# A change to a kernel

A Trainium2 kernel in raw Bass. Each change is traced through the code before it is run; then its result is given, and at the end why.

## The inputs

From the reference program:

~~~python
kernel_name = 'mk_gps_d1_gnn_r8_c70a28'
~~~

The reference program's inputs, by name, type and shape:

~~~text
x: float32 [3750, 256]
src: int32 [60000]
dst: int32 [60000]
edge_type_8: int32 [60000]
L0_gnn_conv_weights: float32 [8, 4, 256, 64]
L0_gnn_attn_l: float32 [8, 4, 64]
L0_gnn_attn_r: float32 [8, 4, 64]
L0_gnn_h_bias: float32 [256]
L0_mix_Wq: float32 [256, 256]
L0_mix_Wk: float32 [256, 256]
L0_mix_Wv: float32 [256, 256]
L0_mix_Wm: float32 [256, 256]
L0_mix_W1: float32 [512, 512]
L0_mix_W2: float32 [512, 256]
L0_mix_g1: float32 [256]
L0_mix_b1: float32 [256]
L0_mix_g2: float32 [256]
L0_mix_b2: float32 [256]
L0_ffn_router_w: float32 [8, 256]
L0_ffn_w1: float32 [8, 256, 256]
L0_ffn_b1: float32 [8, 256]
L0_ffn_w2: float32 [8, 256, 256]
L0_ffn_b2: float32 [8, 256]
~~~

## The kernel

This version passes the check below. Parts that the changes do not touch are left out, as marked.

~~~python
from contextlib import ExitStack
import concourse.bass as bass
from concourse import mybir
ALU = mybir.AluOpType
ACT = mybir.ActivationFunctionType
AX = mybir.AxisListType.X
F32 = mybir.dt.float32
I32 = mybir.dt.int32
ds = bass.ds
N, D, R, H, E = 3750, 256, 8, 4, 60000
HD = D // H
RF = R * D
TN = 125
NT = N // TN
SJ = 3
SN = SJ * TN
NS = N // SN
GE, GJ = 512, 4
NG = -(-E // GE)
EP = NG * GE
EC = EP // 128
NSTEP = NG + NT - 1
NX = 8
KC = D // 128
AH = 32
LN_EPS, ATT_EPS = 1e-5, 1e-6
BIG = 1e38
# ... lines 28 to 34 stand in the diff
    def __call__(self, ins):
        ins.then_inc(self.sem, 1)
        self.count += 1
        return ins
    def wait(self):
        hold(self.eng, self.sem, self.base + self.count)
    def loop(self, trip, per):
        self.per, self.outer = per, self.count
        self.base, self.count = trip * per + self.count, 0
    def close(self, trips):
        assert self.count == self.per, (self.count, self.per)
        self.base, self.count = 0, self.outer + trips * self.per
def hold(eng, sem, value):
    eng.wait_ge(sem, value)
# ... lines 49 to 55 stand in the diff
        def sem(name):
            return ctx.enter_context(nc.semaphore(name))
        psum = ctx.enter_context(nc.psum_tensor("psum", [128, 8, 512], F32))
        bank = [psum[:, i, :] for i in range(8)]
        node_sum = sb("node_sum", [TN, NT, D])
# ... lines 61 to 66 stand in the diff
        arena_f = sb("arena_f", [128, 2 * RF])
# ... lines 68 to 73 stand in the diff
        wkv = sb("wkv", [128, KC, 2 * D])
        w1_s = sb("w1_s", [128, 4, 2 * D])
        w2_s = sb("w2_s", [128, 4, D])
        w_lr = sb("w_lr", [128, KC, 2 * R * H])
        rw_s = sb("rw_s", [NX, D])
        rwT = sb("rwT", [128, KC, NX])
        colv = sb("colv", [128, 2 * KC])
        hb_b2 = sb("hb_b2", [TN, 2, D])
        g2_b = sb("g2_b", [TN, D])
        mb1_s = sb("mb1_s", [128, NX, KC])
        mb2_s = sb("mb2_s", [NX, D])
        ident = sb("ident", [128, 128])
        mask = sb("mask", [128, 128])
        zeros = sb("zeros", [128, 132])
        stats = sb("stats", [TN, NT, 6])
        mv = sb("mv", [TN, NT, 2])
        rstd = sb("rstd", [TN, NT, 1])
        xs = sb("xs", [TN, 2, D])
# ... lines 92 to 112 stand in the diff
        kv_m = sb("kv_m", [128, KC, 128])
# ... lines 114 to 120 stand in the diff
        st2 = sb("st2", [TN, SJ, 6])
        mv2 = sb("mv2", [TN, SJ, 2])
        sd2 = sb("sd2", [TN, SJ, 1])
        last_i = sb("last_i", [NG, 1], I32)
        last_f = sb("last_f", [NG, 2])
        thr = sb("thr", [NG, NT - 1])
        path_cmp = sb("path_cmp", [NG, 2, NSTEP])
        ones = sb("ones", [128, 128])
        path_f = sb("path_f", [128, 3, NSTEP])
        path_i = sb("path_i", [1, 2, NSTEP + 1], I32)
        rec_b = sb("rec_b", [128, U, GJ, 2 + H])
        dst_rel = sb("dst_rel", [128, U, GJ])
        iota_n = sb("iota_n", [128, 128])
        eps_t = sb("eps_t", [128, 1])
        tmp_t = sb("tmp_t", [TN, 2, NT])
        lg_s = sb("lg_s", [TN, 4, SJ, NX])
        rt = sb("rt", [TN, 4, SJ])
        top = sb("top", [TN, SJ, 8])
        top_i = sb("top_i", [TN, SJ, 8], mybir.dt.uint32)
        top_f = sb("top_f", [TN, SJ, 8])
# ... lines 141 to 147 stand in the diff
        rec_in = [s["rec_in0"], s["rec_in1"], s["rec_in2"]]
        row_in = [s["row_in0"], s["row_in1"], s["row_in2"]]
        gath = [s["gath0"], s["gath1"]]
        x_v = x.rearrange("(t p) d -> p t d", p=TN)
        out_v = out.rearrange("(t p) d -> p t d", p=TN)
# ... lines 153 to 159 stand in the diff
                [bank[6][0:TN, 0:D], bank[6][0:TN, D:2 * D], bank[7][0:TN, 0:D]]]
        bias_at = [bank[6][0:TN, 0:D], bank[6][0:TN, D:2 * D], bank[5][0:TN, D:2 * D]]
        WTS = 16 * 15
        def bcast(v, parts):
            return v.rearrange("(a n) -> a n", a=1).broadcast_to([parts, v.shape[0]])
# ... lines 165 to 179 stand in the diff
                sp.dma_start(wkv[:, :, n * D:(n + 1) * D], w.rearrange("(c p) n -> p c n", p=128)).then_inc(s["wts"], 16)
            sp.dma_start(w1_s[:, :, :], W1.rearrange("(c p) n -> p c n", p=128)).then_inc(s["wts"], 16)
            sp.dma_start(w2_s[:, :, :], W2.rearrange("(c p) n -> p c n", p=128)).then_inc(s["wts"], 16)
            sp.dma_start(rw_s[:, :], router).then_inc(s["wts"], 16)
            sp.dma_start(hb_b2[:, 0, :], bcast(h_bias, TN)).then_inc(s["wts"], 16)
            sp.dma_start(hb_b2[:, 1, :], bcast(b2, TN)).then_inc(s["wts"], 16)
            sp.dma_start(g2_b[:, :], bcast(g2, TN)).then_inc(s["wts"], 16)
            with nc.allow_non_contiguous_dma(reason="vectors laid out by feature on the partitions"):
                sp.dma_start(last_i[:, :], dst_ext[1:1 + EP].rearrange("(g k) -> g k", g=NG)[:, GE - 1:GE]).then_inc(s["last"], 16)
                for n, v in ((0, g1), (1, b1)):
                    sp.dma_start(colv[:, n * KC:(n + 1) * KC], v.rearrange("(c p) -> p c", p=128)).then_inc(s["wts"], 16)
                sp.dma_start(mb1_s[:, :, :].rearrange("p e c -> p (e c)"),
                             mb1.rearrange("e (c p) -> p (e c)", p=128)).then_inc(s["wts"], 16)
# ... lines 193 to 200 stand in the diff
            sp.sem_inc(s["stored"], 2)
            with sp.Fori(0, NT // 2) as i:
                for u in range(2):
                    t = 2 * i + u
                    hold(sp, s["f_act"], t + 2)
                    hold(sp, s["f_dve"], t + 2)
                    sp.dma_start(feat_v[:, ds(t, 1), :].rearrange("p t w -> p (t w)"), feat_s[:, u, :]).then_inc(s["f_out"], 16)
# ... lines 208 to 213 stand in the diff
            sp.wait_ge(s["rec_out"], 16)
            sp.wait_ge(s["path_r"], 1)
            with sp.Fori(0, NSTEP // U) as i:
                for u in range(U):
                    hold(sp, s["oh"], U * i + u + 1)
                    g = sp.value_load(path_i[0:1, 0, ds(U * i + u, 1)], min_val=0, max_val=NG - 1)
                    sp.dma_start(rec_b[:, u].rearrange("p j w -> p (j w)"), rec_g[ds(g, 1)].rearrange("g q w -> (g q) w")).then_inc(rec_in[u], 16)
            with sp.Fori(0, NS) as k:
                hold(sp, s["acc"], NX * k + NX + 2)
                sp.dma_start(out_v[:, ds(k * SJ, SJ), :], node_sum[:, ds(k * SJ, SJ), :]).then_inc(s["outd"], 16)
            sp.wait_ge(s["outd"], 16 * NS)
        @block.gpsimd
        def _(pool):
            link = Link(pool, s["pool"])
            link(pool.memset(ident[:, :], 0.0))
            link(pool.memset(ones[:, :], 1.0))
            link(pool.memset(zeros[:, :], 0.0))
# ... lines 231 to 266 stand in the diff
                take(1, 2 * GC * i + GC, i + 1)
            link.close(turns - 1)
            ask(1, (2 * turns - 1) * GC)
            take(0, (2 * turns - 2) * GC, turns)
            take(1, (2 * turns - 1) * GC, turns)
            pool.drain().then_inc(s["gath_use"], 1)
            pool.wait_ge(s["f_out"], 16 * NT)
            with pool.Fori(0, NSTEP // U) as i:
                for u in range(U):
                    hold(pool, rec_in[u], 16 * i + 16)
                    hold(pool, s["slot"], U * i + u + 1)
                    for j in range(GJ):
                        pool.indirect_dma_start(out=ring[:, u, j, 0:D], out_offset=None, in_=feat_rows,
                                                in_offset=bass.IndirectOffsetOnAxis(ap=rec_b[:, u, j, 0:1].bitcast(I32), axis=0),
                                                ).then_inc(row_in[u], 16)
        @block.scalar
        def _(act):
# ... lines 284 to 289 stand in the diff
                    t = 2 * i + u
                    hold(act, s["tp"], t + 3)
# ... lines 292 to 294 left out
                    act.activation(xnT[:, :, ds(t * TN, TN)], v, ACT.Copy).then_inc(s["lr_x"], 1)
            act.wait_ge(s["lr_x"], NT + 2)
            act.wait_ge(s["lr"], NT + 2)
            act.sem_inc(s["vt"], 2)
            act.sem_inc(s["f_act"], 1)
            with act.Fori(0, NT // 2) as i:
                for u in range(2):
                    t = 2 * i + u
                    hold(act, s["f_pe"], t + 1)
                    act.activation(xt[:, u], xnT[:, :, ds(t * TN, TN)], ACT.Copy).then_inc(s["f_xt"], 1)
                    hold(act, s["mk"], t + 1)
                    act.activation(ek[:, u, :], mk[:, u, :], ACT.Exp).then_inc(s["ek"], 1)
                    hold(act, s["kt"], t + 3)
                    hold(act, s["kvm"], t + 1)
                    act.activation(vt[:, u, :, 0:128], bank[4 + u][0:TN, D:2 * D].rearrange("p (c n) -> p c n", c=KC),
                                   ACT.Copy).then_inc(s["vt"], 1)
                    hold(act, s["f_pe01"], t + 1)
                    hold(act, s["stored"], t + 1)
# ... lines 313 to 318 stand in the diff
                act.activation(qt[:, 1], qt[:, 0], ACT.Exp).then_inc(s["q_ex"], 1)
                hold(act, s["ms_var"], k + 1)
                act.activation(sd2[:, :, 0], mv2[:, :, 1], ACT.Sqrt, bias=eps_t[0:TN, :]).then_inc(s["ms_sd"], 1)
                hold(act, s["tpm"], k + 1)
                for c in range(KC):
                    act.activation(msT[:, c, :], bank[6 + c][:, 0:SN], ACT.Identity, scale=colv[:, c:c + 1],
                                   bias=colv[:, KC + c:KC + c + 1]).then_inc(s["msT"], 1)
                hold(act, s["h1"], k + 1)
                act.activation(hT[:, :, :], psum[:, 0:4, 0:SN], ACT.Relu).then_inc(s["h_act"], 1)
# ... lines 328 to 330 left out
            act.activation(logits, run_max[:, :, :], ACT.Exp).then_inc(s["a_ex"], 1)
            act.sem_inc(s["hid"], 2)
            with act.Fori(0, NS) as k:
# ... lines 334 to 336 left out
                act.activation(msT[:, :, :], psum[:, 0:2, 0:SN], ACT.Copy).then_inc(s["x2T"], 1)
                hold(act, s["lg_x"], k + 1)
                act.activation(lg_s[:, 1], lg_s[:, 0], ACT.Exp).then_inc(s["lg_ex"], 1)
                for e in range(NX):
                    hold(act, s["up"], NX * k + e + 1)
                    hold(act, s["down"], NX * k + e + 1)
                    h0 = (e % 2) * KC
                    for c in range(KC):
                        ins = act.activation(hT[:, h0 + c, :], bank[h0 + c][:, 0:SN], ACT.Gelu, bias=mb1_s[:, e, c:c + 1])
                    ins.then_inc(s["hid"], 1)
        @block.vector
        def _(dve):
            link = Link(dve, s["dve"])
            def layer_stats():
                link.wait()
# ... lines 352 to 367 stand in the diff
            link.wait()
            link(dve.tensor_scalar(thr[:, :], thr[:, :], last_f[:, 1:2], None, ALU.is_le))
            link.wait()
            link(dve.tensor_reduce(last_f[:, 1:2], thr[:, :], AX, ALU.add))
            link.wait()
            link(dve.tensor_tensor(last_f[:, 1:2], last_f[:, 1:2], last_f[:, 0:1], ALU.add))
            link.wait()
            dve.tensor_scalar(path_cmp[:, 1, :], path_cmp[:, 0, :], last_f[:, 1:2], None, ALU.is_ge).then_inc(s["path_c"], 1)
            dve.wait_ge(s["rw_tp"], 1)
            dve.tensor_copy(rwT[:, :, :], bank[7][:, 0:KC * NX].rearrange("p (c n) -> p c n", c=KC)).then_inc(s["rw_ev"], 1)
            dve.wait_ge(s["path_p"], 1)
            link(dve.tensor_copy(path_f[:, 1, :], bank[6][:, 0:NSTEP]))
            link.wait()
            link(dve.tensor_tensor(path_f[:, 2, :], path_f[:, 0, :], path_f[:, 1, :], ALU.subtract))
            link(dve.tensor_copy(path_i[0:1, 0, 0:NSTEP], path_f[0:1, 1, :]))
            link(dve.memset(path_i[0:1, 1, :], 0))
            link.wait()
            link(dve.tensor_copy(path_i[0:1, 1, 1:NSTEP + 1], path_f[0:1, 2, :]))
            link.wait()
# ... lines 387 to 395 stand in the diff
                    if c < KC - 1:
                        link(ins)
                        link.wait()
                ins.then_inc(s["wlr"], 1)
            dve.wait_ge(s["x"], 16)
            with dve.Fori(0, NT // 2) as i:
                link.loop(i, 2)
                for u in range(2):
                    link(dve.bn_stats(stats[:, ds(2 * i + u, 1), :].rearrange("p t w -> p (t w)"),
                                      node_sum[:, ds(2 * i + u, 1), :].rearrange("p t w -> p (t w)")))
            link.close(NT // 2)
            link.wait()
            link(dve.tensor_tensor(mv[:, :, 0], stats[:, :, 1], stats[:, :, 4], ALU.add))
            link(dve.tensor_tensor(tmp_t[:, 0, :], stats[:, :, 1], stats[:, :, 4], ALU.subtract))
            link(dve.tensor_tensor(tmp_t[:, 1, :], stats[:, :, 2], stats[:, :, 5], ALU.add))
            link.wait()
            link(dve.tensor_scalar(mv[:, :, 0], mv[:, :, 0], 0.5, None, ALU.mult))
# ... lines 413 to 415 left out
            dve.scalar_tensor_tensor(out=mv[:, :, 1], in0=tmp_t[:, 0, :], scalar=0.25, in1=tmp_t[:, 1, :],
                                     op0=ALU.mult, op1=ALU.add).then_inc(s["stats"], 1)
            dve.wait_ge(s["wts"], WTS)
            link(dve.tensor_tensor(hb_b2[:, 0, :], hb_b2[:, 0, :], hb_b2[:, 1, :], ALU.add))
            dve.wait_ge(s["std"], 1)
            link(dve.reciprocal(rstd[:, :, 0], rstd[:, :, 0]))
            link.wait()
            with dve.Fori(0, NT // 2) as i:
                link.loop(i, 4)
                for u in range(2):
                    t = 2 * i + u
                    row = node_sum[:, ds(t, 1), :].rearrange("p t w -> p (t w)")
# ... lines 428 to 447 stand in the diff
                    hold(dve, s["kvm"], t + 1)
                    dve.scalar_tensor_tensor(out=kt[:, u, :], in0=k_ps, scalar=0.0, in1=ek[:, u, :],
                                             op0=ALU.max, op1=ALU.add).then_inc(s["kt"], 1)
                    hold(dve, s["f_pe"], t + 3)
# ... lines 452 to 457 stand in the diff
                                              in1=mask[:, :], op0=ALU.mult, op1=ALU.mult))
                link(dve.tensor_scalar(ks_m[:, c, :], mask[:, :], bank[6 + c][:, 128:129], None, ALU.mult))
            link.wait()
            dve.sem_inc(s["kv_ready"], 1)
            dve.sem_inc(s["h2_done"], 1)
            with dve.Fori(0, NS) as k:
                link.loop(k, 17)
                hold(dve, s["q"], k + 1)
                q_ps = psum[:, 0:2, 0:SN]
                dve.tensor_scalar(qt[:, 0], q_ps, 0.0, None, ALU.min).then_inc(s["q_mn"], 1)
                hold(dve, s["q_ex"], k + 1)
                dve.scalar_tensor_tensor(out=qt[:, 2], in0=q_ps, scalar=0.0, in1=qt[:, 1],
                                         op0=ALU.max, op1=ALU.add).then_inc(s["q_t"], 1)
# ... lines 471 to 475 left out
                dve.scalar_tensor_tensor(out=msgT[:, :, :], in0=psum[:, 2:4, 0:SN], scalar=float(N), in1=msgT[:, :, :],
                                         op0=ALU.mult, op1=ALU.mult).then_inc(s["msg"], 1)
# ... lines 478 to 480 left out
                layer_stats().then_inc(s["ms_var"], 1)
# ... lines 482 to 494 left out
                for j in range(SJ):
                    link(dve.tensor_scalar(ms[:, j, :], bank[4 + j][0:TN, 0:D], mv2[:, j, 0:1], sd2[:, j, :], ALU.subtract, ALU.mult))
                link.wait()
                dve.sem_inc(s["h2_done"], 1)
                for j in range(SJ):
                    link(dve.tensor_tensor(ms[:, j, :], ms[:, j, :], g2_b[:, :], ALU.mult))
                link.wait()
# ... lines 502 to 507 stand in the diff
                return ap[:, ::-1] if back else ap
            for back in range(2):
                marks = end_run if back else new_run
                for again in range(2):
                    for h in range(H):
                        src = run_max[:, :, h] if back or again else logits[:, :, h]
                        link(dve.tensor_tensor_scan(flip(run_max[:, :, h], back), flip(marks[:, :], back), flip(src, back),
                                                    cin[:, h:h + 1] if again else -BIG, ALU.add, ALU.max))
# ... lines 516 to 525 left out
                    dve.sem_inc(s["a_tail"], 1)
# ... lines 527 to 532 left out
                    dve.sem_inc(s["a_row"], 1)
# ... lines 534 to 536 left out
            dve.tensor_tensor(run_max[:, :, :], logits, run_max[:, :, :], ALU.subtract).then_inc(s["a_sub"], 1)
            dve.wait_ge(s["h1"], NS)
            dve.memset(arena_n[:, :], 0.0).then_inc(s["dve"], 1)
            link.count += 1
            link.wait()
            dve.sem_inc(s["oh"], U)
            dve.sem_inc(s["agg_ev"], 2)
            def add_step(at, psum_row):
                b = dve.value_load(path_i[0:1, 1, at], min_val=0, max_val=NT - 1)
                row = edge_sum[:, ds(b, 1), :].rearrange("p t w -> p (t w)")
                dve.tensor_tensor(row, row, psum_row[0:TN, 0:W], ALU.add).then_inc(s["agg_ev"], 1)
            with dve.Fori(0, NSTEP // U) as i:
                link.loop(i, 3 * U)
                for u in range(U):
                    st = U * i + u
                    hold(dve, row_in[u], 16 * GJ * i + 16 * GJ)
                    rows = ring[:, u, :, 0:D].rearrange("p j (h d) -> p j h d", h=H)
# ... lines 554 to 558 left out
                    dve.tensor_tensor(onehot[:, u], iota_n[:, 0:TN].unsqueeze(1).broadcast_to([128, GJ, TN]),
                                      dst_rel[:, u, :].unsqueeze(2).broadcast_to([128, GJ, TN]), ALU.is_equal).then_inc(s["oh"], 1)
# ... lines 561 to 564 left out
            dve.wait_ge(s["slot"], NSTEP + U)
            dve.wait_ge(s["agg_ev"], NSTEP + 2)
            add_step(slice(NSTEP, NSTEP + 1), bank[U - 1])
            dve.wait_ge(s["agg_ev"], NSTEP + 3)
# ... lines 569 to 573 left out
            dve.sem_inc(s["acc"], 2)
            with dve.Fori(0, NS) as k:
                link.loop(k, 35)
                rows = node_sum[:, ds(k * SJ, SJ), :]
# ... lines 578 to 595 left out
                dve.sem_inc(s["x2n"], 1)
# ... lines 597 to 603 left out
                dve.tensor_tensor(lg_s[:, 0], lg, wide(rt[:, 0, :]), ALU.subtract).then_inc(s["lg_x"], 1)
# ... lines 605 to 623 left out
                link(dve.tensor_tensor(rt[:, 3, :], top[:, :, 1], rt[:, 2, :], ALU.mult))
                link(dve.tensor_tensor(rt[:, 2, :], top[:, :, 0], rt[:, 2, :], ALU.mult))
                experts = iota_n[0:TN, 0:NX].unsqueeze(1).broadcast_to([TN, SJ, NX])
                link(dve.tensor_tensor(lg_s[:, 0], experts, wide(top_f[:, :, 0]), ALU.is_equal))
                link(dve.tensor_tensor(lg_s[:, 1], experts, wide(top_f[:, :, 1]), ALU.is_equal))
                link.wait()
                link(dve.tensor_tensor(lg_s[:, 0], lg_s[:, 0], wide(rt[:, 2, :]), ALU.mult))
                link(dve.tensor_tensor(lg_s[:, 1], lg_s[:, 1], wide(rt[:, 3, :]), ALU.mult))
                link.wait()
                dve.tensor_tensor(lg_s[:, 3], lg_s[:, 0], lg_s[:, 1], ALU.add).then_inc(s["cmb"], 1)
                hold(dve, s["cmb_tp"], k + 1)
                dve.tensor_copy(combT[:, :], bank[7][0:NX, 0:SN]).then_inc(s["cmT"], 1)
                def add_rows(j, y, scale):
                    row = node_sum[:, ds(k * SJ + j, 1), :].rearrange("p t w -> p (t w)")
                    return dve.scalar_tensor_tensor(out=row, in0=y, scalar=scale, in1=row, op0=ALU.mult, op1=ALU.add)
                hold(dve, s["bias"], k + 1)
                for j in range(SJ):
                    link(add_rows(j, bias_at[j], 1.0))
                link.wait()
                dve.sem_inc(s["bias_ev"], 1)
                for e in range(NX):
                    hold(dve, s["down"], NX * k + e + 3)
# ... lines 646 to 648 left out
                    hold(dve, s["acc"], NX * k + e + 3)
            link.close(NS)
        @block.tensor
        def _(pe):
            def product(out_ap, pairs, sem_=None, **kw):
# ... lines 654 to 659 stand in the diff
                ins = pe.transpose(bank[7][:, c * NX:(c + 1) * NX], rw_s[:, c * 128:(c + 1) * 128], ident[0:NX, 0:NX])
# ... lines 661 to 666 stand in the diff
            pe.sem_inc(s["tp"], 2)
            pe.sem_inc(s["lr"], 2)
            lr_ps = psum[0:TN, 4:8, :].rearrange("p b w -> p (b w)")
            with pe.Fori(0, NT // 2) as i:
                for u in range(2):
                    t = 2 * i + u
                    hold(pe, s["xs"], t + 1)
                    hold(pe, s["lr_x"], t + 1)
                    for c in range(KC):
                        ins = pe.transpose(bank[u][:, c * 128:c * 128 + TN], xs[:, u, c * 128:(c + 1) * 128], ident[0:TN, 0:TN])
# ... lines 677 to 682 stand in the diff
                ins = pe.matmul(bank[6 + c][:, 0:129], zeros[0:TN, 0:128], zeros[0:TN, 0:129], start=True, stop=False, skip_group_check=True)
            ins.then_inc(s["kvm"], 1)
            pe.wait_ge(s["kvm"], 1)
            pe.sem_inc(s["kvm"], 1)
            pe.sem_inc(s["f_pe"], 2)
            with pe.Fori(0, NT // 2) as i:
                for u in range(2):
                    t = 2 * i + u
                    hold(pe, s["f_xt"], t + 1)
                    hold(pe, s["vt"], t + 1)
                    hold(pe, s["kt"], t + 1)
                    product(bank[4 + u][0:TN, :], [(xt[:, u, c, :], wkv[:, c, :]) for c in range(KC)]).then_inc(s["f_kv"], 1)
# ... lines 695 to 697 left out
                    ins.then_inc(s["f_pe01"], 1)
# ... lines 699 to 701 left out
                    ins.then_inc(s["f_pe"], 1)
# ... lines 703 to 707 left out
                    ins.then_inc(s["kvm"], 1)
            for c in range(KC):
                ins = pe.matmul(bank[6 + c][:, 0:129], zeros[0:TN, 0:128], zeros[0:TN, 0:129], start=False, stop=True, skip_group_check=True)
            ins.then_inc(s["kvm"], 1)
            pe.wait_ge(s["f_act"], NT + 1)
            pe.wait_ge(s["f_dve"], NT + 1)
            pe.wait_ge(s["kv_ready"], 1)
            with pe.Fori(0, NS) as k:
# ... lines 716 to 724 left out
                ins.then_inc(s["nd"], 1)
# ... lines 726 to 744 left out
            for back in range(2):
# ... lines 746 to 750 left out
                row = carry[:, 2:130] if back else carry[:, 0:128]
                pe.transpose(bank[1][:, 0:H], row, ident[0:H, 0:H]).then_inc(s["a_tpb"], 1)
# ... lines 753 to 755 left out
            product(bank[U - 1][0:TN, 132:W], [(zeros[:, 0:TN], zeros[:, 0:W - 132])]).then_inc(s["slot"], 1)
            pe.wait_ge(s["slot"], 1)
            pe.sem_inc(s["slot"], U - 1)
            with pe.Fori(0, NSTEP // U) as i:
                for u in range(U):
# ... lines 761 to 763 left out
                    product(bank[u][0:TN, 0:W], [(onehot[:, u, j, :], ring[:, u, j, :]) for j in range(GJ)]).then_inc(s["slot"], 1)
            pe.wait_ge(s["agg_ev"], NSTEP + 3)
            pe.wait_ge(s["moe1"], 16)
            pe.sem_inc(s["down"], 2)
# ... lines 768 to 813 left out
def kernel(**inputs):
# ... lines 815 to 821 left out
    pad = EP - E
    arrays["dst_ext"] = _np.concatenate([_np.full(1, -1, dst.dtype), dst, _np.full(pad, N, dst.dtype), _np.full(1, N + 1, dst.dtype)])
    arrays["src_pad"] = _np.concatenate([src, _np.zeros(pad, src.dtype)])
# ... lines 825 to 831 stand in the diff
    return r.results[0]["out_0"]
~~~

## The check

Each version is built for the chip and then run in the instruction-level simulator with its race detector on. The run must end, and the outputs must be finite and agree with the reference within bounds. A version can fail by a data race, a semaphore race, a deadlock, NaN or inf, wrong values, a read of memory that it has not written, or a refusal by the build. The simulator fills memory that was never written with NaN and refuses most reads of bytes that still belong to an earlier tile.

## Change 1, to the kernel above

~~~diff
--- before.py
+++ after.py
@@ -28,7 +28,9 @@
 W = D + H
 U = 3
 GC = 4
-assert N % SN == 0 and EC % (2 * GC) == 0 and NSTEP % U == 0
+RQ = 4
+EQ = EC // RQ
+assert N % SN == 0 and EC % (2 * GC) == 0 and EC % RQ == 0 and NSTEP % U == 0
 class Link:
     def __init__(self, eng, sem):
         self.eng, self.sem, self.base, self.count = eng, sem, 0, 0
@@ -49,7 +51,8 @@
     if not isinstance(value, int):
         eng.nop(nofuse=True)
 def build(nc, x, dst_ext, src_pad, type_pad, conv, attn_l, attn_r, h_bias, Wq, Wk, Wv, Wm, W1, W2,
-          g1, b1, g2, b2, router, mw1, mb1, mw2, mb2, out, feat_t, l_t, r_t, rec_t):
+          g1, b1, g2, b2, router, mw1, mb1, mw2, mb2,
+          out, feat_t, l_t, r_t, rec_t, dst_t, run_t):
     with ExitStack() as ctx:
         def sb(name, shape, dt=F32):
             return ctx.enter_context(nc.sbuf_tensor(name, shape, dt))
@@ -61,6 +64,7 @@
         arena_n = sb("arena_n", [128, NT * W])
         xnT = arena_n[:, 0:KC * N].rearrange("p (c n) -> p c n", c=KC)
         edge_sum = arena_n[0:TN, :].rearrange("p (t w) -> p t w", w=W)
+        arena_h = sb("arena_h", [128, 3 * KC * SN])
         arena_w = sb("arena_w", [128, KC * RF])
         conv_w = arena_w[:, :].rearrange("p (c w) -> p c w", c=KC)
         mw1_s = arena_w[:, :].rearrange("p (e c w) -> p e c w", e=NX, c=KC)
@@ -68,6 +72,9 @@
         attn_b = arena_f[:, 0:RF]
         prod = arena_f[:, RF:2 * RF]
         feat_s = arena_f[0:TN, :].rearrange("p (u w) -> p u w", u=2)
+        r_part = [a[:, 0:EQ * R * H].rearrange("p (k g) -> p k g", g=R * H) for a in (arena_w, arena_f)]
+        attn_rb = arena_h[:, 0:RF]
+        zero_w = arena_n[:, 0:EQ * R * H]
         ring = arena_f[:, 0:U * GJ * W].rearrange("p (u j w) -> p u j w", u=U, j=GJ)
         mw2_s = sb("mw2_s", [128, NX, KC, D])
         wqm = sb("wqm", [128, 2, KC, D])
@@ -92,21 +99,35 @@
         xt = sb("xt", [128, 2, KC, TN])
         src_a = sb("src_a", [128, EC], I32)
         typ_a = sb("typ_a", [128, EC], I32)
-        idx_r = sb("idx_r", [128, EC], I32)
+        dst_f = sb("dst_f", [128, EC])
+        first_i = sb("first_i", [128, 1], I32)
+        first_w = sb("first_w", [128, TN])
+        node_id = sb("node_id", [TN, NT])
+        part_of = sb("part_of", [TN, NT])
+        part_i = sb("part_i", [TN, NT], I32)
+        below = sb("below", [TN, NT])
+        first_at = sb("first_at", [TN, NT + 1])
+        node_at = sb("node_at", [TN, NT])
+        node_at_i = sb("node_at_i", [TN, NT], I32)
+        shift = sb("shift", [TN, 2, TN])
+        keep = sb("keep", [128, EC])
+        r_first = sb("r_first", [128, R * H])
         rec = sb("rec", [128, EC, 2 + H])
         rec_idx = rec[:, :, 0].bitcast(I32)
         new_run = sb("new_run", [128, EC])
         end_run = sb("end_run", [128, EC])
+        typ_f = src_a[:, :].bitcast(F32)
         run_max = sb("run_max", [128, EC, H])
         dst3 = run_max[:, :, :].rearrange("p k h -> p (k h)")[:, 0:3 * EC].rearrange("p (m k) -> p m k", m=3).bitcast(I32)
-        idx_st = sb("idx_st", [128, 2, 2, GC], I32)
-        lr_ring = sb("lr_ring", [128, 2, 2, GC, H])
+        idx_st = sb("idx_st", [128, 2, GC], I32)
+        l_ring = sb("l_ring", [128, 2, GC, H])
         tailf = sb("tailf", [128, 2, H])
         rowf = sb("rowf", [H, 2, 128])
         carry = sb("carry", [H, 130])
         cin = sb("cin", [128, H])
         qt = sb("qt", [128, 3, KC, SN])
         arena_q = qt[:, :, :, :].rearrange("p a c n -> p (a c n)")
+        found = arena_q[0:TN, 0:2 * EC].rearrange("p (u k) -> p u k", u=2)
         mk, ek, kt = (arena_q[0:TN, n * 2 * D:(n + 1) * 2 * D].rearrange("p (u d) -> p u d", u=2) for n in range(3))
         vt = arena_q[0:TN, 6 * D:6 * D + 4 * 129].rearrange("p (u c n) -> p u c n", u=2, c=KC)
         onehot = arena_q[:, 0:U * GJ * TN].rearrange("p (u j n) -> p u j n", u=U, j=GJ)
@@ -114,7 +135,6 @@
         ks_m = sb("ks_m", [128, KC, 128])
         msgT = sb("msgT", [128, KC, SN])
         ms = sb("ms", [TN, SJ, D])
-        arena_h = sb("arena_h", [128, 3 * KC * SN])
         hT = arena_h[:, 0:2 * KC * SN].rearrange("p (c n) -> p c n", c=2 * KC)
         msT = arena_h[:, 2 * KC * SN:].rearrange("p (c n) -> p c n", c=KC)
         lr_s = arena_h[0:TN, 0:NT * 2 * R * H].rearrange("p (t w) -> p t w", t=NT)
@@ -141,7 +161,7 @@
         combT = sb("combT", [NX, SN])
         s = {k: sem("s_" + k) for k in (
             "x wts conv attn edges last moe1 consts dve act pool stats std xs tp lr_x xt lr lr_ev lr_out "
-            "wlr f_xt f_kv f_pe01 f_pe f_act f_dve f_out stored kvm mk ek kt vt kv_ready q q_mn q_ex q_t nd msg m ms_var "
+            "wlr zeroed run_z dst_out d0 d0_bc d0_ev part found0 found1 found_ev first_up shifted node_pos scat r_first_in r_part r_load0 r_load1 r_sel edge_r f_xt f_kv f_pe01 f_pe f_act f_dve f_out stored kvm mk ek kt vt kv_ready q q_mn q_ex q_t nd msg m ms_var "
             "ms_sd ms tpm msT h1 h_act h2 h2_var h2_sd h2_done idx gath0 gath1 gath_use a_tail a_tp a_row a_tpb "
             "a_sub a_ex rec_out path_c path_p path_r rec_in0 rec_in1 rec_in2 row_in0 row_in1 row_in2 slot oh "
             "agg_ev rw_tp rw_ev x2_var x2_sd x2n x2tp x2T lg lg_x lg_ex cmb cmb_tp cmT bias bias_ev up hid down acc outd").split()}
@@ -153,7 +173,9 @@
         feat_v = feat_t.rearrange("(t p) w -> p t w", p=TN)
         feat_rows = feat_t.rearrange("n (r d) -> (n r) d", r=R)
         l_rows = l_t.rearrange("n (r h) -> (n r) h", h=H)
-        r_rows = r_t.rearrange("n (r h) -> (n r) h", h=H)
+        run_q = run_t[0:EP, :].rearrange("(p k) w -> p (k w)", p=128)
+        found_in = [s["found0"], s["found1"]]
+        right = run_max[:, :, :]
         rec_g = rec_t.rearrange("(g q j) w -> g q (j w)", g=NG, j=GJ)
         logits = rec[:, :, 2:2 + H]
         y_at = [[bank[4][0:TN, 0:D], bank[4][0:TN, D:2 * D], bank[5][0:TN, 0:D]],
@@ -165,15 +187,21 @@
         block = ctx.enter_context(nc.Block())
         @block.sync
         def _(sp):
+            for m in range(3):
+                sp.dma_start(dst3[:, m, :], dst_ext[m:m + EP].rearrange("(p k) -> p k", p=128)).then_inc(s["edges"], 16)
+            sp.dma_start(src_a[:, :], src_pad.rearrange("(p k) -> p k", p=128)).then_inc(s["edges"], 16)
+            sp.dma_start(typ_a[:, :], type_pad.rearrange("(p k) -> p k", p=128)).then_inc(s["edges"], 16)
             for c in range(KC):
                 sp.dma_start(conv_w[:, c, :].rearrange("p (g d) -> p g d", d=HD),
                              conv.rearrange("r h i d -> i (r h) d")[c * 128:(c + 1) * 128]).then_inc(s["conv"], 16)
             sp.dma_start(attn_b, bcast(attn_l.rearrange("r h d -> (r h d)"), 128)).then_inc(s["attn"], 16)
+            sp.dma_start(attn_rb, bcast(attn_r.rearrange("r h d -> (r h d)"), 128)).then_inc(s["attn"], 16)
             sp.dma_start(node_sum[:, :, :], x_v).then_inc(s["x"], 16)
-            for m in range(3):
-                sp.dma_start(dst3[:, m, :], dst_ext[m:m + EP].rearrange("(p k) -> p k", p=128)).then_inc(s["edges"], 16)
-            sp.dma_start(src_a[:, :], src_pad.rearrange("(p k) -> p k", p=128)).then_inc(s["edges"], 16)
-            sp.dma_start(typ_a[:, :], type_pad.rearrange("(p k) -> p k", p=128)).then_inc(s["edges"], 16)
+            sp.wait_ge(s["d0"], 1)
+            sp.dma_start(dst_t.rearrange("(p k) -> p k", p=128), dst_f[:, :]).then_inc(s["dst_out"], 16)
+            sp.wait_ge(s["zeroed"], 1)
+            for q in range(RQ):
+                sp.dma_start(run_q[:, q * EQ * R * H:(q + 1) * EQ * R * H], zero_w).then_inc(s["run_z"], 16)
             for n, w in ((0, Wq), (1, Wm)):
                 sp.dma_start(wqm[:, n], w.rearrange("(c p) n -> p c n", p=128)).then_inc(s["wts"], 16)
             for n, w in ((0, Wk), (1, Wv)):
@@ -193,8 +221,6 @@
             sp.dma_start(mb2_s[:, :], mb2).then_inc(s["wts"], 16)
             sp.dma_start(mw2_s[:, :, :, :].rearrange("p e c n -> p (e c) n"),
                          mw2.rearrange("e (c p) n -> p (e c) n", p=128)).then_inc(s["wts"], 16)
-            sp.wait_ge(s["wlr"], 1)
-            sp.dma_start(attn_b, bcast(attn_r.rearrange("r h d -> (r h d)"), 128)).then_inc(s["attn"], 16)
             sp.wait_ge(s["lr_ev"], 1)
             sp.dma_start(l_t.rearrange("(t p) w -> p t w", p=TN), lr_s[:, :, 0:R * H]).then_inc(s["lr_out"], 16)
             sp.dma_start(r_t.rearrange("(t p) w -> p t w", p=TN), lr_s[:, :, R * H:2 * R * H]).then_inc(s["lr_out"], 16)
@@ -208,6 +234,13 @@
                     hold(sp, s["f_out"], 16 * (t + 1))
                     sp.sem_inc(s["stored"], 1)
             sp.wait_ge(s["f_pe"], NT + 2)
+            sp.wait_ge(s["scat"], 16 * NT)
+            for q in range(RQ):
+                if q > 1:
+                    sp.wait_ge(s["r_sel"], q - 1)
+                sp.dma_start(r_part[q % 2].rearrange("p k g -> p (k g)"), run_q[:, q * EQ * R * H:(q + 1) * EQ * R * H],
+                             ).then_inc(s["r_load%d" % (q % 2)], 16)
+            sp.wait_ge(s["r_sel"], RQ)
             sp.dma_start(mw1_s.rearrange("p e c n -> p (e c) n"), mw1.rearrange("e (c p) n -> p (e c) n", p=128)).then_inc(s["moe1"], 16)
             sp.wait_ge(s["a_ex"], 1)
             sp.dma_start(rec_t.rearrange("(p k) w -> p (k w)", p=128), rec[:, :, :].rearrange("p k w -> p (k w)")).then_inc(s["rec_out"], 16)
@@ -231,36 +264,52 @@
             link(pool.memset(eps_t[:, :], LN_EPS))
             link(pool.memset(vt[:, :, :, 128:129], 1.0))
             for tile, step, base, mul in ((iota_n[:, :], 1, 0, 0), (thr[:, :], TN, TN, 0), (path_cmp[:, 0, :], 1, 0, 0),
-                                          (path_f[:, 0, :], 1, 0, 0), (last_f[:, 0:1], 0, 1, 1)):
+                                          (path_f[:, 0, :], 1, 0, 0), (last_f[:, 0:1], 0, 1, 1), (node_id[:, :], TN, 0, 1)):
                 link(pool.iota(tile, pattern=[[step, tile.shape[1]]], base=base, channel_multiplier=mul,
                                allow_small_or_imprecise_dtypes=True))
             link.wait()
             link(pool.affine_select(out=ident[:, :], in_=ident[:, :], compare_op=ALU.not_equal, fill=1.0,
                                     base=0, pattern=[[-1, 128]], channel_multiplier=1))
+            link(pool.affine_select(out=shift[:, 0, :], in_=zeros[0:TN, 0:TN], compare_op=ALU.not_equal, fill=1.0,
+                                    base=-1, pattern=[[-1, TN]], channel_multiplier=1))
+            link(pool.affine_select(out=shift[:, 1, :], in_=zeros[0:TN, 0:TN], compare_op=ALU.not_equal, fill=1.0,
+                                    base=TN - 1, pattern=[[-1, TN]], channel_multiplier=TN))
             link(pool.affine_select(out=mask[:, :], in_=ones[:, :], compare_op=ALU.is_ge, fill=0.0,
                                     base=0, pattern=[[-AH, 128 // AH], [0, AH]], channel_multiplier=1))
             link.wait()
             pool.affine_select(out=mask[:, :], in_=mask[:, :], compare_op=ALU.is_ge, fill=0.0,
                                base=AH - 1, pattern=[[AH, 128 // AH], [0, AH]], channel_multiplier=-1).then_inc(s["consts"], 1)
+            pool.wait_ge(s["part"], 1)
+            pool.wait_ge(s["dst_out"], 16)
+            for t in range(NT):
+                if t > 1:
+                    pool.wait_ge(s["found_ev"], t - 1)
+                pool.indirect_dma_start(out=found[:, t % 2, :], out_offset=None, in_=dst_t.rearrange("(p k) -> p k", p=128),
+                                        in_offset=bass.IndirectOffsetOnAxis(ap=part_i[:, t:t + 1], axis=0)).then_inc(found_in[t % 2], 16)
             pool.wait_ge(s["idx"], 1)
             pool.wait_ge(s["lr_out"], 32)
             def ask(u, col):
-                link(pool.tensor_copy(idx_st[:, u, 0, :], rec_idx[:, ds(col, GC)]))
-                link(pool.tensor_copy(idx_st[:, u, 1, :], idx_r[:, ds(col, GC)]))
-                link.wait()
-                for n, rows in ((0, l_rows), (1, r_rows)):
-                    for c in range(GC):
-                        pool.indirect_dma_start(out=lr_ring[:, u, n, c, :], out_offset=None, in_=rows,
-                                                in_offset=bass.IndirectOffsetOnAxis(ap=idx_st[:, u, n, c:c + 1], axis=0),
-                                                ).then_inc(gath[u], 16)
+                link(pool.tensor_copy(idx_st[:, u, :], rec_idx[:, ds(col, GC)]))
+                link.wait()
+                for c in range(GC):
+                    pool.indirect_dma_start(out=l_ring[:, u, c, :], out_offset=None, in_=l_rows,
+                                            in_offset=bass.IndirectOffsetOnAxis(ap=idx_st[:, u, c:c + 1], axis=0),
+                                            ).then_inc(gath[u], 16)
             def take(u, col, times):
-                hold(pool, gath[u], times * (2 * GC * 16))
-                link(pool.tensor_tensor(logits[:, ds(col, GC), :], lr_ring[:, u, 0], lr_ring[:, u, 1], ALU.add))
+                hold(pool, gath[u], times * (GC * 16))
+                link(pool.tensor_copy(logits[:, ds(col, GC), :], l_ring[:, u]))
                 link.wait()
             turns = EC // (2 * GC)
             ask(0, 0)
+            pool.wait_ge(s["node_pos"], 1)
+            pool.wait_ge(s["run_z"], 16 * RQ)
+            for t in range(NT):
+                pool.indirect_dma_start(out=run_t, out_offset=bass.IndirectOffsetOnAxis(ap=node_at_i[:, t:t + 1], axis=0),
+                                        in_=lr_s[:, t, R * H:2 * R * H], in_offset=None).then_inc(s["scat"], 16)
+            pool.indirect_dma_start(out=r_first[:, :], out_offset=None, in_=r_t,
+                                    in_offset=bass.IndirectOffsetOnAxis(ap=first_i[:, 0:1], axis=0)).then_inc(s["r_first_in"], 16)
             with pool.Fori(0, turns - 1) as i:
-                link.loop(i, 6)
+                link.loop(i, 4)
                 ask(1, 2 * GC * i + GC)
                 take(0, 2 * GC * i, i + 1)
                 ask(0, 2 * GC * i + 2 * GC)
@@ -284,6 +333,7 @@
             act.wait_ge(s["stats"], 1)
             act.wait_ge(s["consts"], 1)
             act.activation(rstd[:, :, 0], mv[:, :, 1], ACT.Sqrt, bias=eps_t[0:TN, :]).then_inc(s["std"], 1)
+            act.wait_ge(s["run_z"], 16 * RQ)
             act.sem_inc(s["lr_x"], 2)
             with act.Fori(0, NT // 2) as i:
                 for u in range(2):
@@ -313,6 +363,7 @@
                     act.activation(feat_s[:, u, 0:1024].rearrange("p (n w) -> p n w", n=2), psum[0:TN, 0:2, :],
                                    ACT.Copy).then_inc(s["f_act"], 1)
             act.wait_ge(s["lr_out"], 32)
+            act.wait_ge(s["scat"], 16 * NT)
             act.sem_inc(s["h_act"], 1)
             with act.Fori(0, NS) as k:
                 hold(act, s["q_mn"], k + 1)
@@ -352,16 +403,38 @@
                 for j in range(SJ):
                     ins = dve.bn_aggr(mv2[:, j, :], st2[:, j, :])
                 return ins
+            link(dve.memset(arena_n[:, :], 0.0))
+            link.wait()
+            dve.sem_inc(s["zeroed"], 1)
             dve.wait_ge(s["edges"], 16 * 5)
+            link(dve.tensor_copy(dst_f[:, :], dst3[:, 1, :]))
+            dve.wait_ge(s["consts"], 1)
+            link.wait()
+            link(dve.tensor_scalar(first_w[:, :], ones[:, 0:TN], dst_f[:, 0:1], None, ALU.mult))
+            link(dve.tensor_scalar(first_i[:, :], dst3[:, 1, 0:1], float(N - 1), None, ALU.min))
+            link.wait()
+            dve.sem_inc(s["d0"], 1)
             link(dve.scalar_tensor_tensor(out=rec_idx, in0=src_a[:, :], scalar=float(R), in1=typ_a[:, :], op0=ALU.mult, op1=ALU.add))
             link(dve.tensor_copy(rec[:, :, 1], dst3[:, 1, :]))
-            link(dve.tensor_scalar(idx_r[:, :], dst3[:, 1, :], float(N - 1), float(R), ALU.min, ALU.mult))
             link(dve.tensor_tensor(new_run[:, :], dst3[:, 0, :], dst3[:, 1, :], ALU.not_equal))
             link(dve.tensor_tensor(end_run[:, :], dst3[:, 1, :], dst3[:, 2, :], ALU.not_equal))
             link.wait()
+            link(dve.tensor_copy(typ_f, typ_a[:, :]))
+            link(dve.tensor_scalar(keep[:, :], new_run[:, :], -1.0, 1.0, ALU.mult, ALU.add))
+            link.wait()
             link(dve.tensor_scalar(new_run[:, :], new_run[:, :], -BIG, None, ALU.mult))
-            link(dve.tensor_scalar(end_run[:, :], end_run[:, :], -BIG, None, ALU.mult))
-            dve.tensor_tensor(idx_r[:, :], idx_r[:, :], typ_a[:, :], ALU.add).then_inc(s["idx"], 1)
+            dve.tensor_scalar(end_run[:, :], end_run[:, :], -BIG, None, ALU.mult).then_inc(s["idx"], 1)
+            dve.wait_ge(s["d0_bc"], 1)
+            cmp = arena_q[0:TN, 0:5 * 128].rearrange("p (t n) -> p t n", t=5)
+            for t in range(0, NT, 5):
+                link(dve.tensor_tensor(cmp, bank[5][0:TN, 0:128].unsqueeze(1).broadcast_to([TN, 5, 128]),
+                                       node_id[:, t:t + 5].unsqueeze(2).broadcast_to([TN, 5, 128]), ALU.is_lt))
+                link.wait()
+                link(dve.tensor_reduce(part_of[:, t:t + 5], cmp, AX, ALU.add))
+                link.wait()
+            link(dve.tensor_scalar(part_of[:, :], part_of[:, :], -1.0, 0.0, ALU.add, ALU.max))
+            link.wait()
+            dve.tensor_copy(part_i[:, :], part_of[:, :]).then_inc(s["part"], 1)
             dve.wait_ge(s["last"], 16)
             dve.wait_ge(s["consts"], 1)
             link(dve.tensor_copy(last_f[:, 1:2], last_i[:, :]))
@@ -387,9 +460,9 @@
             dve.tensor_scalar(path_f[:, 2, :], path_f[:, 2, :], float(TN), None, ALU.mult).then_inc(s["path_r"], 1)
             for side in range(2):
                 dve.wait_ge(s["conv"], 16 * KC)
-                dve.wait_ge(s["attn"], 16 * (side + 1))
+                dve.wait_ge(s["attn"], 32)
                 for c in range(KC):
-                    link(dve.tensor_tensor(prod, conv_w[:, c, :], attn_b, ALU.mult))
+                    link(dve.tensor_tensor(prod, conv_w[:, c, :], attn_rb if side else attn_b, ALU.mult))
                     link.wait()
                     ins = dve.tensor_reduce(w_lr[:, c, side * R * H:(side + 1) * R * H],
                                             prod.rearrange("p (g d) -> p g d", d=HD), AX, ALU.add)
@@ -428,20 +501,40 @@
                     hold(dve, s["tp"], t + 1)
                     dve.tensor_scalar(xs[:, u, :], row, mv[:, ds(t, 1), 0], rstd[:, ds(t, 1), 0],
                                       ALU.subtract, ALU.mult).then_inc(s["xs"], 1)
-                    hold(dve, s["xs"], t + 1)
-                    link(dve.tensor_tensor(row, row, xs[:, u, :], ALU.add))
-                    link.wait()
-                    link(dve.tensor_tensor(row, row, hb_b2[:, 0, :], ALU.add))
+                    hold(dve, found_in[u], 16 * i + 16)
+                    link(dve.tensor_scalar(found[:, u, :], found[:, u, :], node_id[:, ds(t, 1)], None, ALU.is_lt))
+                    link.wait()
+                    link(dve.tensor_reduce(below[:, ds(t, 1)], found[:, u, :], AX, ALU.add))
+                    link.wait()
+                    dve.sem_inc(s["found_ev"], 1)
             link.close(NT // 2)
+            link(dve.scalar_tensor_tensor(out=first_at[:, 0:NT], in0=part_of[:, :], scalar=float(EC), in1=below[:, :],
+                                          op0=ALU.mult, op1=ALU.add))
+            link(dve.memset(first_at[:, NT:NT + 1], float(E)))
+            link.wait()
+            dve.sem_inc(s["first_up"], 1)
+            link(dve.tensor_scalar(node_id[:, :], node_id[:, :], float(EP), None, ALU.add))
+            dve.wait_ge(s["shifted"], 1)
+            link(dve.tensor_tensor(node_at[:, :], bank[2][0:TN, 0:NT], first_at[:, 0:NT], ALU.is_gt))
+            link.wait()
+            link(dve.tensor_tensor(first_at[:, 0:NT], first_at[:, 0:NT], node_id[:, :], ALU.subtract))
+            link.wait()
+            link(dve.tensor_tensor(node_at[:, :], node_at[:, :], first_at[:, 0:NT], ALU.mult))
+            link.wait()
+            link(dve.tensor_tensor(node_at[:, :], node_at[:, :], node_id[:, :], ALU.add))
+            link.wait()
+            dve.tensor_copy(node_at_i[:, :], node_at[:, :]).then_inc(s["node_pos"], 1)
             dve.wait_ge(s["lr"], NT + 2)
             dve.tensor_copy(lr_s[:, :, :].rearrange("p t w -> p (t w)"),
                             psum[0:TN, 4:8, :].rearrange("p b w -> p (b w)")[:, 0:NT * 2 * R * H]).then_inc(s["lr_ev"], 1)
             dve.sem_inc(s["kt"], 2)
             dve.sem_inc(s["f_dve"], 1)
             with dve.Fori(0, NT // 2) as i:
+                link.loop(i, 6)
                 for u in range(2):
                     t = 2 * i + u
                     k_ps = bank[4 + u][0:TN, 0:D]
+                    row = node_sum[:, ds(t, 1), :].rearrange("p t w -> p (t w)")
                     hold(dve, s["f_kv"], t + 1)
                     dve.tensor_scalar(mk[:, u, :], k_ps, 0.0, None, ALU.min).then_inc(s["mk"], 1)
                     hold(dve, s["ek"], t + 1)
@@ -452,6 +545,32 @@
                     hold(dve, s["stored"], t + 1)
                     dve.tensor_copy(feat_s[:, u, 1024:2048].rearrange("p (n w) -> p n w", n=2),
                                     psum[0:TN, 2:4, :]).then_inc(s["f_dve"], 1)
+                    link(dve.tensor_scalar(xs[:, u, :], row, mv[:, ds(t, 1), 0], rstd[:, ds(t, 1), 0], ALU.subtract, ALU.mult))
+                    link.wait()
+                    link(dve.tensor_tensor(row, row, xs[:, u, :], ALU.add))
+                    link.wait()
+                    link(dve.tensor_tensor(row, row, hb_b2[:, 0, :], ALU.add))
+            link.close(NT // 2)
+            dve.wait_ge(s["r_first_in"], 16)
+            for q in range(RQ):
+                part = r_part[q % 2]
+                dve.wait_ge(s["r_load%d" % (q % 2)], 16 * (q // 2 + 1))
+                for g in range(R * H):
+                    link(dve.tensor_tensor_scan(part[:, :, g], keep[:, q * EQ:(q + 1) * EQ], part[:, :, g],
+                                                r_first[:, g:g + 1], ALU.mult, ALU.add))
+                link.wait()
+                is_type = arena_q[:, 0:EQ * R].rearrange("p (k r) -> p k r", r=R)
+                if q < RQ - 1:
+                    link(dve.tensor_copy(r_first[:, :], part[:, EQ - 1, :]))
+                link(dve.tensor_tensor(is_type, typ_f[:, q * EQ:(q + 1) * EQ].unsqueeze(2).broadcast_to([128, EQ, R]),
+                                       iota_n[:, 0:R].unsqueeze(1).broadcast_to([128, EQ, R]), ALU.is_equal))
+                link.wait()
+                part4 = part.rearrange("p k (r h) -> p k r h", h=H)
+                link(dve.tensor_tensor(part4, part4, is_type.unsqueeze(3).broadcast_to([128, EQ, R, H]), ALU.mult))
+                link.wait()
+                dve.tensor_reduce(right[:, q * EQ:(q + 1) * EQ, :], part.rearrange("p k (r h) -> p k h r", h=H), AX,
+                                  ALU.add).then_inc(s["r_sel"], 1)
+            dve.wait_ge(s["r_sel"], RQ)
             dve.wait_ge(s["kvm"], NT + 3)
             for c in range(KC):
                 link(dve.scalar_tensor_tensor(out=kv_m[:, c, :], in0=bank[6 + c][:, 0:128], scalar=1.0 / N,
@@ -502,6 +621,8 @@
                 link(dve.tensor_tensor(node_sum[:, ds(k * SJ, SJ), :], node_sum[:, ds(k * SJ, SJ), :], ms[:, :, :], ALU.add))
             link.close(NS)
             dve.wait_ge(s["gath_use"], 1)
+            link(dve.tensor_tensor(logits, logits, right, ALU.add))
+            link.wait()
             link(dve.scalar_tensor_tensor(out=logits, in0=logits, scalar=0.2, in1=logits, op0=ALU.mult, op1=ALU.max))
             link.wait()
             def flip(ap, back):
@@ -654,6 +775,8 @@
                 for n, (w, m) in enumerate(pairs):
                     ins = pe.matmul(out_ap, w, m, start=n == 0, stop=n == len(pairs) - 1, skip_group_check=True)
                 return ins
+            pe.wait_ge(s["d0"], 1)
+            product(bank[5][0:TN, 0:128], [(first_w[:, :], ident[:, :])]).then_inc(s["d0_bc"], 1)
             pe.wait_ge(s["wts"], WTS)
             pe.wait_ge(s["consts"], 1)
             for c in range(KC):
@@ -661,6 +784,7 @@
             ins.then_inc(s["rw_tp"], 1)
             pe.wait_ge(s["path_c"], 1)
             product(bank[6][:, 0:NSTEP], [(ones[0:NG, :], path_cmp[:, 1, :])]).then_inc(s["path_p"], 1)
+            pe.wait_ge(s["part"], 1)
             pe.wait_ge(s["wlr"], 2)
             pe.wait_ge(s["rw_ev"], 1)
             pe.wait_ge(s["path_r"], 1)
@@ -677,6 +801,9 @@
                     ins.then_inc(s["tp"], 1)
                     hold(pe, s["xt"], t + 1)
                     product(lr_ps[:, ds(t * 2 * R * H, 2 * R * H)], [(xt[:, u, c, :], w_lr[:, c, :]) for c in range(KC)]).then_inc(s["lr"], 1)
+            pe.wait_ge(s["first_up"], 1)
+            product(bank[2][0:TN, 0:NT], [(shift[:, 0, :], first_at[:, 0:NT]), (shift[:, 1, :], first_at[:, 1:NT + 1])]).then_inc(s["shifted"], 1)
+            pe.wait_ge(s["node_pos"], 1)
             pe.wait_ge(s["lr_ev"], 1)
             pe.wait_ge(s["lr_x"], NT + 2)
             for c in range(KC):
@@ -825,7 +952,8 @@
     arrays["type_pad"] = _np.concatenate([typ, _np.zeros(pad, typ.dtype)])
     args = {k: nc.dram_tensor(f"in_{k}", a.shape, _mybir.dt.from_np(a.dtype), kind="ExternalInput").ap() for k, a in arrays.items()}
     args["out"] = nc.dram_tensor("out_0", (N, D), F32, kind="ExternalOutput").ap()
-    for name, shape in (("feat_t", (N, RF)), ("l_t", (N, R * H)), ("r_t", (N, R * H)), ("rec_t", (EP, 2 + H))):
+    for name, shape in (("feat_t", (N, RF)), ("l_t", (N, R * H)), ("r_t", (N, R * H)), ("rec_t", (EP, 2 + H)),
+                        ("dst_t", (EP,)), ("run_t", (EP + N, R * H))):
         args[name] = nc.dram_tensor(name, shape, F32).ap()
     build(nc, **args)
     r = _run(nc, [{f"in_{k}": a for k, a in arrays.items()}], core_ids=[0])
~~~

### Trace

1. Hunks in order.
 - Constants: RQ=4, EQ=118.
 - New DRAM tensors: dst_t, run_t.
 - SBUF: arena_h moves up. Aliases r_part, attn_rb, zero_w, found, typ_f and right appear. idx_r goes, idx_st and lr_ring shrink. About a dozen small tiles are added.
 - New semaphores: zeroed, run_z, dst_out, d0, d0_bc, d0_ev, part, found0/1, found_ev, first_up, shifted, node_pos, scat, r_first_in, r_part, r_load0/1, r_sel, edge_r.
 - SP: edges load first, then dst_t, zeroing of run_t, and later four r_part loads.
 - Pool: shift matrices, found gathers, the scatter to run_t, the r_first gather; ask and take handle only l.
 - ACT: waits on run_z and scat.
 - DVE: prologue, part search, below counts, node positions, scans, one-hot select, late add of right; residual rows move into the feature loop.
 - PE: products into banks 5 and 2.

2. Constants: NG=118, EP=60416, EC=472, NT=30, NSTEP=147. 472%8=0, 472%4=0 and 147%3=0, so the assert holds. EQ*R*H=3776 floats fits arena_w and arena_f (4096) and arena_n (7800). attn_rb 2048 fits arena_h 2250. found 944 ends below vt at 1536.

3. Space, in floats per partition.
 - node_sum 7680, arena_n 7800, arena_h 2250, arena_w, arena_f and mw2_s 12288: 30018.
 - wqm through w_lr 5248: 35266. rw_s through mb2_s 1316: 36582. ident, mask, zeros, stats, mv, rstd, xs, xt 1670: 38252. src_a and typ_a 944: 39196.
 - New tiles dst_f 472, first_i 1, first_w 125, seven node tiles 211, shift 250, keep 472, r_first 32: 40759.
 - rec, new_run, end_run, run_max 5664: 46423. idx_st through cin 438: 46861. qt 2250, kv_m and ks_m 512, msgT 750, ms 768: 51141. The remaining tiles 2046: 53187.
 - That is 212748 bytes. The usable space is about 212,800, so fewer than 100 bytes remain if tensors are packed without padding. Rounding every tile to 32 bytes would add about 532 bytes and exceed the limit. The Trainium skill's SBUF page gives only "about 208 KiB" usable and does not say how raw tensors are padded. This stays an open margin.

4. Is arena_n safe? DVE memsets it, waits, then increments zeroed. SP waits 1 and issues four DMAs to run_z. ACT's `act.wait_ge(s["run_z"], 16 * RQ)` precedes the first xnT write, and 64 means all four landed.

5. Start-up cycle? SP waits d0, which needs edges (issued first) and consts (Pool alone). PE waits d0, then writes bank 5. DVE waits d0_bc, and part follows. PE waits part before lr products reach bank 5. No cycle appears.

6. Search maths. first_w.T @ ident gives d0[q] in every row. part_of is count(d0<node)-1, floored at 0. below counts edges under the node in that part, so part*472+below is the first edge with dst>=node; padding has dst 3750. cmp uses arena_q columns 0:640, read before part lets Pool write found.

7. found slots: Pool t=2 needs found_ev 1 (tile 0 consumed), and t=29 needs 28 (tiles 0..27). DVE holds found_in[u] at 16, 32, ..., 240. Only one DMA per semaphore is in flight. found_ev follows link.wait(). Link count is 2 per tile, 4 per trip, matching loop(i, 4).

8. Shift: shift0 is 1 at k=m+1. shift1 is 1 where 124+125k-m=0, so k=0, m=124, taking first_at[0,t+1]. The last column is E. node_at is first_at when the next is greater, otherwise EP+node, at most 64165 of 64166 rows, and all are distinct. Bank 2 is read before node_pos, on which PE waits before moving on. node_id+EP is linked and a later wait covers it.

9. Scatter: Pool waits lr_out 32, node_pos and run_z 64 before writing run_t. All 30 DMAs share scat, but both readers wait for 480. lr_s shares arena_h with msT and hT; ACT waits scat 480 before its message loop, so lr_s survives.

10. Could r_part overwrite feat_s or conv_w? SP passed `hold(sp, s["f_out"], 16 * (t + 1))` for every t and then f_pe NT+2. q=2 waits r_sel 1 and q=3 waits r_sel 2, the consumers of the same slots. The r_first copy has its link.wait() before r_sel. mw1 waits r_sel 4.

11. Scan: state=keep*state+part. A run start has keep 0 and the placed row; elsewhere part is zero. A run crossing a partition begins with r_first, that node's r row; between quarters it is the last column. Padding resets to zero at edge 60000. Is_type covers arena_q 0:944 after the final ek read; kt and vt lie above. right writes run_max after the last dst3 read, and nothing else touches it until logits are summed.

12. Is end_run, no longer linked, read unsafely? Its write increments idx, Pool waits idx before gath_use, and DVE waits gath_use before the scans. That orders it.

13. Pool loop: ask and take each link once, four per trip, matching loop(i, 4). gath values are 64*times. typ_f overwrites src_a only after rec_idx is complete.

14. Moved rows: three links per tile, 6 per trip. xs rewrites follow lr NT+2, so all transposes have read it. hb_b2 was waited earlier, and msg adds to node_sum come afterwards.

15. Operands: cmp has one PSUM input, the part4 product has three free dims, and all starts are at partition 0. Pool touches no PSUM.

16. Forecast: ordering, counts and values close. The riskiest new access is r_part over arena_f, closed by the f_out hold. The remaining danger is a build refusal from the margin of fewer than 100 bytes in step 3, which no printed line decides. A pass is expected, with that reservation.

Verdict before the run: it passes the check (chance of passing: 62 in 100).

### Result

The version was refused by the build.

~~~text
AssertionError: ran out of SBUF while allocating tensor combT (dt.float32[8, 375]); need 1500B, have 1056B (base=228288, top=229344)
  line 958, in kernel: build(nc, **args)
  line 161, in build: combT = sb("combT", [NX, SN])
  line 58, in sb: return ctx.enter_context(nc.sbuf_tensor(name, shape, dt))
~~~

## Trying a fix

Step 3 left this margin open, and the build closes it: `combT`, the last tile, needs 1500 bytes and has 1056, so 444 are missing. A repair must free that much. `first_w` takes 500 and dies at `d0_bc`, before `cmp` first fills `arena_q`, so it can live there.

~~~diff
--- before.py
+++ after.py
@@ -102,5 +102,4 @@
         dst_f = sb("dst_f", [128, EC])
         first_i = sb("first_i", [128, 1], I32)
-        first_w = sb("first_w", [128, TN])
         node_id = sb("node_id", [TN, NT])
         part_of = sb("part_of", [TN, NT])
@@ -128,4 +127,5 @@
         qt = sb("qt", [128, 3, KC, SN])
         arena_q = qt[:, :, :, :].rearrange("p a c n -> p (a c n)")
+        first_w = arena_q[:, 0:TN]
         found = arena_q[0:TN, 0:2 * EC].rearrange("p (u k) -> p u k", u=2)
         mk, ek, kt = (arena_q[0:TN, n * 2 * D:(n + 1) * 2 * D].rearrange("p (u d) -> p u d", u=2) for n in range(3))
~~~

Removing 500 bytes moves the base to at most 227788, so `combT` ends at 229288 or below, under the top of 229344. The new alias is ordered: the product that reads `first_w` raises `d0_bc`, and the vector engine waits for it before writing `cmp`. The `vt` memset starts at column 1664, clear of columns 0:125. The remaining risk is a second fault in the large change that the refusal hid. Chance of passing: 77 in 100.

The patched version failed with a data race.

~~~text
RaceCondition: Single-core race (core 0)
WRITE(arena_f) without proper synchronization with prior op READ(arena_f) which is DVE instruction #42, but this WRITE is only synchronized with DVE instructions through #41.
Prior Instruction I-997 : DVE TensorReduce wait:S[s_dve]>=36 out=[dt.float32@w_lr_set+64:[[128, 128], [1, 32]]] in=[dt.float32@arena_f_set+2048:[[4096, 128], [64, 32], [1, 64]]] op=AluOpType.add axis=AxisListType.X  update:S[s_wlr]++1
Current Instruction I-1000 : DVE TensorTensor wait:S[s_attn]>=32 out=[dt.float32@arena_f_set+2048:[[4096, 128], [1, 2048]]] in=[dt.float32@arena_w_set:[[4096, 128], [1, 2048]], dt.float32@arena_h_set:[[2250, 128], [1, 2048]]] op=AluOpType.mult  update:S[s_dve]++1
~~~

### A second try, on top of the first

The first fault is gone: `combT` now allocates, and a race that the refusal hid shows. The last `tensor_reduce` of side 0 reads `prod` (`arena_f` from element 2048) and raises only `wlr`. The first product of side 1 overwrites `prod` after waiting only for `conv` and for `attn` at 32. Before change 1 that wait was enough, because the sync engine waited for `wlr` at 1 before it loaded `attn_r`. The change loads `attn_rb` at once, deleted that wait, and set `dve.wait_ge(s["attn"], 32)`, which orders nothing behind the reduce. Steps 1 to 16 do not follow this pair. A repair can make side 1 wait for `wlr` at 1 on the vector engine itself. Moving the load back would cure it too, but would undo the early load.

~~~diff
--- before.py
+++ after.py
@@ -462,4 +462,6 @@
                 dve.wait_ge(s["conv"], 16 * KC)
                 dve.wait_ge(s["attn"], 32)
+                if side:
+                    dve.wait_ge(s["wlr"], 1)
                 for c in range(KC):
                     link(dve.tensor_tensor(prod, conv_w[:, c, :], attn_rb if side else attn_b, ALU.mult))
~~~

The reduce of side 0 raises `wlr` on completion, so the wait puts the write to `prod` behind its read. It cannot deadlock: the increment comes from an earlier instruction of the same engine. The second `wlr` increment follows the wait, and the tensor engine still sees 2. No space or link count changes. The later reuses of `arena_q`, `arena_f` and `arena_h` appear ordered through `r_load0`, `f_out` and `scat`. What remains is another fault still hidden in so large a change. Chance of passing: 76 in 100.

The patched version passed the check.

The run confirms that `combT` fits once `first_w` shares `arena_q`, and that a wait for `wlr` at 1 closes the reported race; the patched version was not run on a chip. Both edits cure their faults for the check. The second try's remark that moving the load back would cure the race too holds only if side 0 waits for `attn` at 16 again: with 32 it would wait for a load that itself waits for side 0's `wlr`, which is a deadlock. The wait gives up any overlap between the last reduce of side 0 and the first product of side 1, as the earlier code did. No run tested the change's other hunks alone.

## Why change 1 failed

The builder places SBUF tensors by a running base, and base plus size must not exceed top. That rule comes from the refusal. Change 1 adds 1563 words per partition and removes 512, a net 4204 bytes. Rounding each new tensor up to 32 bytes adds 116, giving 4320. By that arithmetic the earlier kernel kept 3876 bytes after `combT`. The 32-byte rounding is inferred, with 128 bytes of reserve beyond the 16 KiB descriptor scratch of the Trainium skill's SBUF page; together they fit the base exactly.

The second fault has its own rule, which comes from the race report: a vector engine instruction that writes a buffer without reading it, as the product writes `prod`, must be ordered after the last read of it by an earlier vector engine instruction, even though both are on one engine, by a wait on that read's increment or on an increment that is itself ordered after the read, or by an explicit drain. The earlier kernel had that order through a load that the sync engine issued late.

On a chip. The build refuses this version, so no program exists and nothing reaches a chip.

The trace in hindsight. Step 3 holds the cause of the refusal and does not decide it. Its 53187 words and 212748 bytes recount correctly, and so does "about 532 bytes": rounding gives 213280, already more than 400 over the about 212,800 usable. It then calls this "an open margin", and step 16 says that "no printed line decides" it. The pass was assumed from perfect packing. More than fifty tensors, one-word ones such as `first_i`, `last_i` and `eps_t` among them, shared fewer than 100 bytes. The step's own rounded figure made refusal the better forecast.

No step traced the order of the attention hunk; step 2 only sized `attn_rb`. The first try's run then showed the race on `prod` that the refusal had hidden, so the words "ordering, counts and values close" in step 16 were false. The patched version adds the missing wait and passes.

To carry over. When a change adds many small SBUF tensors and the packed total comes within a few hundred bytes of the limit, total it again with each tensor rounded up to 32 bytes, as this message's base fits. If the rounded sum is over, forecast a refusal. When a change moves a load earlier, list what the old wait for that load also ordered, and check that each of those pairs still has a wait.
